# A change to a kernel

A Trainium2 kernel in raw Bass. Each change is traced through the code before it is run; then its result is given, and at the end why.

## The inputs

From the reference program:

~~~python
kernel_name = 'mk_macaron_d2_jaxref_r8_5c6e75'
~~~

The reference program's inputs, by name, type and shape:

~~~text
L0_attn_x: float32 [8, 512, 128]
L0_attn_A: float32 [32, 32]
L0_attn_Bm: float32 [32, 32]
L0_attn_C: float32 [128, 32]
L0_attn_D: float32 [128]
L0_attn_W_in: float32 [32, 128]
L0_attn_b_in: float32 [32]
L0_ffn_gate_w: float32 [8, 128]
L0_ffn_w1: float32 [8, 128, 512]
L0_ffn_b1: float32 [8, 512]
L0_ffn_w2: float32 [8, 512, 128]
L0_ffn_b2: float32 [8, 128]
L1_attn_w_qkv: float32 [128, 384]
L1_attn_w_out: float32 [128, 128]
L1_ffn_ln_gamma: float32 [128]
L1_ffn_ln_beta: float32 [128]
L1_ffn_mu: float32 [128, 16, 16]
L1_ffn_scale: float32 [1]
L1_ffn_w1: float32 [16, 128, 32]
L1_ffn_b1: float32 [16, 32]
L1_ffn_w2: float32 [16, 32, 128]
L1_ffn_b2: float32 [16, 128]
~~~

## The kernel

This version passes the check below. Parts that the changes do not touch are left out, as marked.

~~~python
from contextlib import ExitStack
import concourse.bass as bass
import numpy as np
from concourse import mybir
F32 = mybir.dt.float32
BF16 = mybir.dt.bfloat16
I32 = mybir.dt.int32
ALU = mybir.AluOpType
ACT = mybir.ActivationFunctionType
AX = mybir.AxisListType
P = 128
B, S, D = 8, 512, 128
T = B * S // P
TB = S // P
N = 32
NJ = P // N
LEVELS = 9
E, F = 8, 512
FC = F // P
ROWS = T + E - 1
# ... lines 21 to 25 left out
STACK = DH * len(Q_PART)
# ... lines 27 to 34 left out
C_ALL = C_ONE + 256
R_COS, R_SIN, R_MQ, R_MK, R_ALL = 0, S, 2 * S, 2 * S + P, 2 * S + 2 * P
def shape_constants():
# ... lines 38 to 40 left out
    c[:, C_EM:C_EM + E * T] = np.repeat(np.arange(E) - E, T)
# ... lines 42 to 65 left out
class Chain:
    def __init__(self, engine, sem, n=0):
        self.engine, self.sem, self.n = engine, sem, n
    def mark(self, instruction):
        instruction.then_inc(self.sem, 1)
        self.n += 1
    def sync(self):
        self.engine.wait_ge(self.sem, self.n)
    def __call__(self, instruction):
        self.mark(instruction)
        self.sync()
def build(nc, a, consts, rotary, out, xhat_dram, yrow_dram, stages="fsf"):
    ctx = ExitStack()
    with ctx:
        def sb(name, shape, dt=F32):
            return ctx.enter_context(nc.sbuf_tensor(name, shape, dt))
        def sem(name):
            return ctx.enter_context(nc.semaphore(name))
        psum = ctx.enter_context(nc.psum_tensor("psum", [P, 8 * 512], F32))
        bank = [psum[:, 512 * i:512 * i + 512] for i in range(8)]
        psum_pair = [psum[:, 1024 * i + 1024:1024 * i + 2048] for i in range(2)]
        x = sb("x", [P, T, D])
        cst = sb("cst", [P, C_ALL])
        ident = cst[:, C_ID:C_ID + P]
# ... lines 90 to 95 left out
        xh = sb("xh", [P, 8, D])
# ... lines 97 to 108 left out
        w1 = arena2[:, 0:4096].rearrange("p (e f) -> p e f", e=E)
        w2 = arena2[:, 4096:8192].rearrange("p (e c d) -> p e c d", e=E, c=FC)
        b1rows = arena2[:, 8192:10240].bitcast(BF16)
        b2rows = arena2[:, 10240:10752].bitcast(BF16)
# ... lines 113 to 115 left out
        gateT = sb("gateT", [P, E])
        gate_rows = arena4[0:E, 6400:6400 + D]
        r_log = carve(arena4, 0, (E, T))
        r_exp = carve(arena4, 256, (E, T))
        r_eq = carve(arena4, 512, (E, T))
        r_one = carve(arena4, 768, (E, T))
        r_onebf = carve(arena4, 5840, (E, T), BF16)
        r_tot = carve(arena4, 1024, (E, T))
        r_scan = carve(arena4, 1280, (E, T))
        r_t = carve(arena4, 1536, (8, T))
        r_e = sb("r_e", [P, 8, E])
        r_ti = sb("r_ti", [P, 3, T], I32)
        r_ei = sb("r_ei", [P, 2, E], I32)
        expert_cmp = carve(arena4, 5248, (ROWS, E))[0:1]
# ... lines 130 to 137 left out
        xg = carve(arena4, 1792, (AHEAD, D))
# ... lines 139 to 141 left out
        yg = carve(arena4, 4864, (3, D))
        yback = arena[:, 0:T * D].rearrange("p (t d) -> p t d", t=T)
        win_rows = arena3[0:N, 9600:9728]
        win_z = carve(arena3, 8448, (NJ, P))
        bm_rows = carve(arena3, 9472, (NJ, N))[0:N]
        bm_diag = arena3[:, 9216:9344]
        c_rows = carve(arena3, 9344, (NJ, N))
        c_diag = carve(arena3, 7936, (NJ, D))
        b_in = sb("b_in", [P, 1])
        d_rep = arena3[:, 9728:9856]
        a_pow = carve(arena3, 6144, (LEVELS, 64 + P))
        a_powT = carve(arena3, 8960, (2, P))
# ... lines 154 to 157 left out
        gamma = sb("gamma", [P, D])
        beta = sb("beta", [P, D])
        mscale = sb("mscale", [P, 1])
        mw1 = sb("mw1", [P, ME, MH])
        mw2 = sb("mw2", [P, MG, D])
        mb1 = sb("mb1", [P, MG])
        mb2 = sb("mb2", [P, 2, D])
        xn = carve(arena3, 0, (T, D))
        square = carve(arena4, 0, (8, D))
# ... lines 167 to 170 left out
        slot_in = carve(arena2, 10240, (2, D))
# ... lines 172 to 184 left out
        ident_bf = sb("ident_bf", [P, P], BF16)
        wqkv = sb("wqkv", [P, 3 * D])
        wqk = sb("wqk", [P, 4, P])
        wout = sb("wout", [P, D])
        q_stack = [carve(arena, 4096 * i, (H, S), BF16) for i in range(2)]
        k_stack = [carve(arena2, 4096 * i, (H, S), BF16) for i in range(2)]
        prob_e = [carve(arena3, TB * E_LEN * i, (TB, E_LEN)) for i in range(2)]
        v_aug = [carve(arena4, 2048 * i, (TB, H, 32)) for i in range(2)]
        o_t = [carve(arena4, 4096 + 2048 * i, (TB, S)) for i in range(2)]
        raw = sb("raw", [P, 2, S])
        rope = carve(arena2, 8192, (2, S))
        cut = sb("cut", [P, 2, 3, S], BF16)
        neg_m = sb("neg_m", [P, 2, TB, H])
        m_left = sb("m_left", [P, TB, DH])
        m_cut = sb("m_cut", [P, 2, TB, 3, H // 2], BF16)
        m_rows = carve(arena2, 10240, (2, S), BF16)[0:3 * H // 2]
        o_den = sb("o_den", [P, H])
        o_tok = carve(arena2, 9216, (TB, D))
        o_hd = arena2[:, 9728:9728 + S]
        attw_in, att_w = sem("attw_in"), sem("att_w")
        mixw_in, mix_set = sem("mixw_in"), [sem(f"mix_set{i}") for i in range(4)]
        x_in = [sem(f"x_in{i}") for i in range(4)]
        cst_in, w1_in, w2_in, bias_in, biasrow_in = (sem(n) for n in (
            "cst_in", "w1_in", "w2_in", "bias_in", "biasrow_in"))
# ... lines 209 to 215 stand in the diff
            if "a" in stages:
                sp.dma_start(rot[:], rotary).then_inc(attw_in, 16)
                sp.dma_start(wqkv[:], a["L1_attn_w_qkv"]).then_inc(attw_in, 16)
                sp.dma_start(wout[:], a["L1_attn_w_out"]).then_inc(attw_in, 16)
            if "m" in stages:
                sp.dma_start(mu[:], a["L1_ffn_mu"].rearrange("d e s -> d (e s)")).then_inc(mixw_in, 16)
                sp.dma_start(gamma[:], a["L1_ffn_ln_gamma"].partition_broadcast(P)).then_inc(mixw_in, 16)
                sp.dma_start(beta[:], a["L1_ffn_ln_beta"].partition_broadcast(P)).then_inc(mixw_in, 16)
                sp.dma_start(mscale[:], a["L1_ffn_scale"].partition_broadcast(P)).then_inc(mixw_in, 16)
                sp.dma_start(mw1[:], a["L1_ffn_w1"].rearrange("e d h -> d e h")).then_inc(mixw_in, 16)
                for q in range(MG):
                    sp.dma_start(mw2[MH * q:MH * q + MH], a["L1_ffn_w2"].rearrange("(g q) h d -> q h g d", q=MG)[q]).then_inc(mixw_in, 16)
                    sp.dma_start(mb1[MH * q:MH * q + MH], a["L1_ffn_b1"].rearrange("(g q) h -> q h g", q=MG)[q],
                                 allow_slow_non_contiguous=True).then_inc(mixw_in, 16)
                for e in range(ME):
                    h, r = e // 8, MS * (e % 8)
# ... lines 232 to 238 stand in the diff
                mix_loads(sp)
                return
            sp.dma_start(bsplit[:, 0, 0, :], a["L0_ffn_b1"].rearrange("e f -> (e f)").rearrange("(p i) -> p i", p=P)).then_inc(bias_in, 16)
            sp.dma_start(bsplit[:, 1, 0, 0:8], a["L0_ffn_b2"].rearrange("e f -> (e f)").rearrange("(p i) -> p i", p=P)).then_inc(bias_in, 16)
            mix_loads(sp)
            sp.dma_start(w1[:], a["L0_ffn_w1"].rearrange("e d f -> d e f")).then_inc(w1_in, 16)
            sp.wait_ge(bias_cut, 1)
            sp.wait_ge(rows_zeroed, 2)
            for r in range(3):
# ... lines 248 to 253 stand in the diff
                for j in range(NJ):
                    act.dma_start(bm_rows[:, j, :], a["L0_attn_Bm"]).then_inc(scanw_in, 16)
                    act.dma_start(c_rows[:, j, :], a["L0_attn_C"]).then_inc(scanw_in, 16)
                    act.dma_start(b_in[N * j:N * j + N, :], a["L0_attn_b_in"].rearrange("(n o) -> n o", o=1)).then_inc(scanw_in, 16)
                act.dma_start(d_rep[:], a["L0_attn_D"].partition_broadcast(P)).then_inc(scanw_in, 16)
                act.wait_ge(zeroed, 1)
                for j in range(NJ):
# ... lines 261 to 274 stand in the diff
            nc.vector.tensor_copy(iota_bf[:], cst[:, C_IOTA:C_IOTA + P])
            nc.vector.memset(ones_bf[:], 1.0)
            chain(nc.vector.memset(ones3[:], 0.0))
            nc.vector.memset(ones3[0:3, :], 1.0).then_inc(bf_ready, 1)
            if "f" in stages:
                dve.wait_ge(bias_in, 32)
            for w, n in ((0, 32), (1, 8)) if "f" in stages else ():
                v, left = bsplit[:, w, 0, 0:n], bsplit[:, w, 1, 0:n]
                part = [bparts[:, w, r, 0:n] for r in range(3)]
                chain(nc.vector.tensor_copy(part[0], v))
                chain(nc.vector.tensor_tensor(left, v, part[0], ALU.subtract))
# ... lines 286 to 327 stand in the diff
        stats_chain = Chain(None, sem("stats_v"))
        taken = set()
        def stats_take(dve, n, g):
            if n == len(stages) or ("take", n, g) in taken:
                return
            taken.add(("take", n, g))
            stats_chain.engine = dve
            if n == 0:
                dve.wait_ge(x_in[g], 16)
            else:
                dve.wait_ge(x_done[n], GT * g + GT)
            for t in range(GT * g, GT * g + GT):
                nc.vector.bn_stats(half_stats[:, t, :], x[:, t, :]).then_inc(stat_sem, 1)
            dve.wait_ge(stat_sem, T * n + GT * g + GT)
            c = slice(GT * g, GT * g + GT)
            me, m2e, mo, m2o = (half_stats[:, c, k] for k in (1, 2, 4, 5))
            nc.vector.tensor_tensor(st[:, 2, c], me, mo, ALU.add)
            nc.vector.tensor_tensor(st[:, 3, c], me, mo, ALU.subtract)
            stats_chain(nc.vector.tensor_tensor(st[:, 4, c], m2e, m2o, ALU.add))
            nc.vector.tensor_scalar(mean[:, c], st[:, 2, c], 0.5, None, ALU.mult)
            stats_chain(nc.vector.scalar_tensor_tensor(st[:, 5, c], st[:, 3, c], float(P // 4), st[:, 3, c], ALU.mult, ALU.mult))
            stats_chain(nc.vector.tensor_tensor(st[:, 6, c], st[:, 4, c], st[:, 5, c], ALU.add))
            scale, shift = ((1.0 + EPS) / P, EPS * EPS) if stages[n] == "m" else (1.0 / P, EPS)
            nc.vector.tensor_scalar(st[:, 7, c], st[:, 6, c], scale, shift, ALU.mult, ALU.add).then_inc(var_sem, 1)
        def stats_root(act, n, g):
            if n == len(stages) or ("root", n, g) in taken:
                return
            taken.add(("root", n, g))
            c = slice(GT * g, GT * g + GT)
            act.wait_ge(var_sem, GROUPS * n + g + 1)
            nc.scalar.activation(st[:, 8, c], st[:, 7, c], ACT.Sqrt).then_inc(root_sem, 1)
        def stats_finish(dve, n, g):
            if n == len(stages) or ("finish", n, g) in taken:
                return
            taken.add(("finish", n, g))
            c = slice(GT * g, GT * g + GT)
# ... lines 364 to 372 left out
        def normalise_scalar(act, n, s, at, copy_to, stored=None, stored_at=None):
            def tiles(g):
                act.wait_ge(ready_sem, GROUPS * n + g + 1)
                for r in range(GT):
# ... lines 377 to 380 left out
                    t = slice(GT * g + r, GT * g + r + 1)
                    nc.scalar.activation(xh[:, r, :], x[:, GT * g + r, :], ACT.Identity, bias=shift_by[:, t],
                                         scale=rstd[:, t]).then_inc(s["normed"], 1)
                for h in range(2):
                    act.wait_ge(s["turned"], at["turned"] + GT * g + TB * h + TB)
                    nc.scalar.copy(xT[:, h, :], bank[h][:]).then_inc(s["xT_ready"], 1)
            stats_root(act, n, 0)
            for g in range(1, GROUPS):
                stats_root(act, n, g)
                tiles(g - 1)
            tiles(GROUPS - 1)
        FFN_COUNTS = dict(v=0, normed=T, turned=T, xT_ready=B, gated=B, log_ready=1, exp_ready=1,
                          one_ready=1, ranked=1, hot_ready=1, inverted=1, rows_ready=1, expert_ready=1, g_turned=ROWS,
                          xgT=ROWS, h_mm=ROWS, h_relu=ROWS, h_turned=ROWS, hT_ready=ROWS, y_mm=ROWS, y_ready=ROWS)
        RING_COUNTS = dict(stored=[16 * 4] * 2, gathered=[16 * len(range(i, ROWS, AHEAD)) for i in range(AHEAD)],
                           scattered=[16 * len(range(i, ROWS, 3)) for i in range(3)], back=[16] * 4)
        ffn_sems = {k: sem(f"f_{k}") for k in FFN_COUNTS}
        ffn_rings = {k: [sem(f"f_{k}{i}") for i in range(len(v))] for k, v in RING_COUNTS.items()}
        chains = {"f": 0, "m": 0}
        def ffn(n):
            s, at = ffn_sems, {k: v * stages[:n].count("f") for k, v in FFN_COUNTS.items()}
            stored, gathered, scattered, back = (ffn_rings[k] for k in RING_COUNTS)
            for k, counts in RING_COUNTS.items():
                at[k] = [v * stages[:n].count("f") for v in counts]
            def sync(sp):
                rows = xhat_dram.rearrange("(t p) d -> p t d", p=P)
                with sp.Fori(0, 4) as i:
                    for h in range(2):
                        sp.wait_ge(s["normed"], at["normed"] + 8 * i + 4 * h + 4)
                        sp.dma_start(rows[:, bass.ds(8 * i + 4 * h, 4), :], xh[:, 4 * h:4 * h + 4, :]).then_inc(stored[h], 16)
                for q in range(3):
                    sp.wait_ge(scattered[q], at["scattered"][q] + 16 * (ROWS // 3))
                for q in range(4):
                    sp.dma_start(yback[:, 8 * q:8 * q + 8, :],
                                 yrow_dram.rearrange("(t p) d -> p t d", p=P)[:, 8 * q:8 * q + 8, :]).then_inc(back[q], 16)
            def vector(dve):
                chain = Chain(dve, s["v"], chains["f"])
                dve.wait_ge(s["gated"], at["gated"] + B)
                chain(nc.vector.tensor_copy(r_log[:], bank[2][:, 0:T * E].rearrange("p (t e) -> p e t", e=E)))
                by_token = lambda v: v.rearrange("p e t -> p t e")
                over_e = lambda v: v.unsqueeze(1).to_broadcast([P, E, T])
                over_t = lambda v: v.unsqueeze(2).to_broadcast([P, E, T])
                top, esum, prob, first, dest, lane, row = (r_t[:, k, :] for k in range(7))
                em = cst[:, C_EM:C_EM + E * T].rearrange("p (e t) -> p e t", e=E)
                chain(nc.vector.tensor_reduce(top, by_token(r_log[:]), AX.X, ALU.max))
                nc.vector.tensor_tensor(r_exp[:], r_log[:], over_e(top), ALU.subtract).then_inc(s["log_ready"], 1)
                chain(nc.vector.tensor_tensor(r_eq[:], r_log[:], over_e(top), ALU.is_equal))
                chain(nc.vector.tensor_tensor(r_scan[:], r_eq[:], em, ALU.mult))
                chain(nc.vector.tensor_reduce(first, by_token(r_scan[:]), AX.X, ALU.min))
                chain(nc.vector.tensor_tensor(r_one[:], em, over_e(first), ALU.is_equal))
                nc.vector.tensor_copy(r_onebf[:], r_one[:]).then_inc(s["one_ready"], 1)
                dve.wait_ge(s["exp_ready"], at["exp_ready"] + 1)
                chain(nc.vector.tensor_reduce(esum, by_token(r_log[:]), AX.X, ALU.add))
                chain(nc.vector.reciprocal(prob, esum))
                chain(nc.vector.tensor_scalar(prob, prob, 0.5, None, ALU.mult))
                dve.wait_ge(s["ranked"], at["ranked"] + 1)
                chain(nc.vector.tensor_copy(r_tot[:], bank[3][:, 256:512].rearrange("p (e t) -> p e t", e=E)))
                flat = lambda v: v.rearrange("p e t -> p (e t)")
                one = cst[:, C_ONE:C_ONE + 256]
# ... lines 440 to 445 left out
                nc.vector.tensor_tensor_scan(tiles_to, one[:, 0:E], tiles, 0.0, ALU.mult, ALU.add)
                chain(nc.vector.tensor_tensor_scan(cnt_to, one[:, 0:E], cnt, 0.0, ALU.mult, ALU.add))
# ... lines 448 to 464 left out
                ramp = cst[:, C_TILE:C_TILE + ROWS].unsqueeze(1).to_broadcast([P, T, ROWS])
                tcol = cst[:, C_TCOL:C_TCOL + T].unsqueeze(2).to_broadcast([P, T, ROWS])
                chain(nc.vector.tensor_tensor(tile_hot[:, 2], ramp, row.unsqueeze(2).to_broadcast([P, T, ROWS]), ALU.is_equal))
                nc.vector.tensor_tensor(tile_hot[:, 0], tile_hot[:, 2], tcol, ALU.mult)
                nc.vector.tensor_scalar(tile_hot[:, 1], tile_hot[:, 2], cst[:, C_P1:C_P1 + 1], None, ALU.mult).then_inc(s["hot_ready"], 1)
                ends = r_e[0:1, 2, :].unsqueeze(1).to_broadcast([1, ROWS, E])
                tile_no = cst[0:1, C_TILE:C_TILE + ROWS].unsqueeze(2).to_broadcast([1, ROWS, E])
                chain(nc.vector.tensor_tensor(expert_cmp[:], ends, tile_no, ALU.is_le))
                chain(nc.vector.tensor_reduce(expert_f[:], expert_cmp[:], AX.X, ALU.add))
                nc.vector.tensor_scalar(expert_of[:], expert_f[:], float(E - 1), None, ALU.min).then_inc(s["expert_ready"], 1)
# ... lines 475 to 483 left out
                    dve.wait_ge(s["h_turned"], at["h_turned"] + j + 1)
                    nc.vector.tensor_copy(hidT[:, k % 2].rearrange("p c m -> p (c m)"), bank[4 + k % 2][:]).then_inc(s["hT_ready"], 1)
                def result(j, k, used):
                    dve.wait_ge(s["y_mm"], at["y_mm"] + j + 1)
                    if later(used):
                        dve.wait_ge(scattered[k % 3], at["scattered"][k % 3] + used)
                    nc.vector.tensor_copy(yg[:, k % 3, :], bank[6 + k % 2][:, 0:D]).then_inc(s["y_ready"], 1)
                def six(i):
                    for k in range(6):
                        hidden(6 * i + k + 1, k + 1)
                        result(6 * i + k, k, 16 * (2 * i + k // 3))
                hidden(0, 0)
                peeled(dve, 0, 6, six)
                for j in range(36, ROWS):
                    if j + 1 < ROWS:
                        hidden(j + 1, j + 1)
                    result(j, j, 16 * (j // 3))
                for g in range(GROUPS):
                    dve.wait_ge(back[g], at["back"][g] + 16)
                    for t in range(GT * g, GT * g + GT):
                        nc.vector.scalar_tensor_tensor(x[:, t, :], yback[:, t, :], prob[:, t:t + 1], x[:, t, :],
                                                       ALU.mult, ALU.add).then_inc(x_done[n + 1], 1)
                    stats_after(dve, n + 1, g)
            def scalar(act):
# ... lines 508 to 513 stand in the diff
                def relu(j, k):
                    act.wait_ge(s["h_mm"], at["h_mm"] + j + 1)
                    nc.scalar.activation(hid[:, k % 2, :], bank[2 + k % 2][:], ACT.Relu).then_inc(s["h_relu"], 1)
                tokens(0, 0)
                with act.Fori(0, 6) as i:
                    for k in range(6):
                        tokens(6 * i + k + 1, k + 1)
                        relu(6 * i + k, k)
                for j in range(36, ROWS):
                    if j + 1 < ROWS:
                        tokens(j + 1, j + 1)
                    relu(j, j)
            def tensor(pe):
                if n == stages.index("f"):
                    pe.wait_ge(placed_w, 1)
                with pe.Fori(0, 4) as i:
                    for h in range(2):
                        for k in range(TB):
                            pe.wait_ge(s["normed"], at["normed"] + 8 * i + 4 * h + k + 1)
                            pe.transpose(bank[h][:, k * P:k * P + P], xh[:, 4 * h + k, :], ident).then_inc(s["turned"], 1)
                    for h in range(2):
                        pe.wait_ge(s["xT_ready"], at["xT_ready"] + 2 * i + h + 1)
                        for k in range(TB):
                            last = pe.matmul(bank[2][:, bass.ds((8 * i + 4 * h + k) * E, E)], xT[:, h, k * P:k * P + P],
                                             gateT[:], start=True, stop=True)
                        last.then_inc(s["gated"], 1)
                pe.wait_ge(bf_ready, 1)
                pe.wait_ge(s["one_ready"], at["one_ready"] + 1)
# ... lines 542 to 547 stand in the diff
                last.then_inc(s["inverted"], 1)
                pe.wait_ge(s["rows_ready"], at["rows_ready"] + 1)
                pe.wait_ge(s["expert_ready"], at["expert_ready"] + 1)
                pe.wait_ge(w1_in, 16)
                pe.wait_ge(w2_in, 16)
                pe.wait_ge(biasrow_in, 16 * 6)
                def turn_in(j, k, have):
                    pe.wait_ge(gathered[k % AHEAD], at["gathered"][k % AHEAD] + have)
                    pe.transpose(bank[k % 2][:, 0:P], xg[:, k % AHEAD, :], ident).then_inc(s["g_turned"], 1)
                def up(j, k):
                    e = pe.value_load(expert_of[0:1, bass.ds(j, 1)], min_val=0, max_val=E - 1)
                    pe.wait_ge(s["xgT"], at["xgT"] + j + 1)
                    pe.matmul(bank[2 + k % 2][:], ones3[:], b1rows[:, bass.ds(e * F, F)], start=True, stop=False)
                    pe.matmul(bank[2 + k % 2][:], xgT[:, k % 2, :], w1[:, bass.ds(e, 1), :], start=False, stop=True).then_inc(s["h_mm"], 1)
                def turn_hidden(j, k):
                    pe.wait_ge(s["h_relu"], at["h_relu"] + j + 1)
                    for c in range(FC):
                        last = pe.transpose(bank[4 + k % 2][:, c * P:c * P + P], hid[:, k % 2, c * P:c * P + P], ident)
                    last.then_inc(s["h_turned"], 1)
                def down(j, k):
                    e = pe.value_load(expert_of[0:1, bass.ds(j, 1)], min_val=0, max_val=E - 1)
                    pe.wait_ge(s["hT_ready"], at["hT_ready"] + j + 1)
                    if later(j):
                        pe.wait_ge(s["y_ready"], at["y_ready"] + j)
                    pe.matmul(bank[6 + k % 2][:, 0:D], ones3[:], b2rows[:, bass.ds(e * D, D)], start=True, stop=False)
                    for c in range(FC):
                        last = pe.matmul(bank[6 + k % 2][:, 0:D], hidT[:, k % 2, c, :], w2[:, bass.ds(e, 1), c, :],
# ... lines 575 to 612 left out
        def scan(n):
            s = {k: sem(f"s{n}_{k}") for k in (
                "v normed turned xT_ready u_mm u_kept ub_mm level_mm level_done d_added y_mm").split()}
            at = dict.fromkeys(s, 0)
            def vector(dve):
                chain = Chain(dve, s["v"])
# ... lines 619 to 621 left out
                for l in range(LEVELS):
# ... lines 623 to 635 left out
            def gpsimd(pool):
                pool.wait_ge(scanw_in, 16 * (2 + 3 * NJ))
                with pool.Fori(0, B) as b:
                    pool.wait_ge(s["normed"], TB * b + TB)
                    tiles = x[:, bass.ds(TB * b, TB), :]
                    pool.tensor_tensor(tiles, tiles, d_rep[:].unsqueeze(1).to_broadcast([P, TB, D]), ALU.add).then_inc(s["d_added"], 1)
            def scalar(act):
                normalise_scalar(act, n, s, at, xT)
                act.wait_ge(scanw_in, 16 * (2 + 3 * NJ))
# ... lines 645 to 647 left out
            def tensor(pe):
                for g in range(2):
                    with pe.Fori(0, 2) as i:
                        for h in range(2):
                            for k in range(TB):
                                pe.wait_ge(s["normed"], 16 * g + 8 * i + 4 * h + k + 1)
                                pe.transpose(bank[h][:, k * P:k * P + P], xh[:, 4 * h + k, :], ident).then_inc(s["turned"], 1)
                        for h in range(2):
                            pe.wait_ge(s["xT_ready"], 4 * g + 2 * i + h + 1)
                            for k in range(TB):
                                last = pe.matmul(bank[2 + g][:, bass.ds((2 * i + h) * P, P)], win_z[:, k, :],
                                                 xT[:, h, k * P:k * P + P], start=(k == 0), stop=(k == TB - 1))
                            last.then_inc(s["u_mm"], 1)
                for g in range(2):
                    pe.wait_ge(s["u_kept"], g + 1)
                    pe.matmul(bank[4 + g][:], bm_diag[:], half(u1, g), start=True, stop=True).then_inc(s["ub_mm"], 1)
                for l in range(LEVELS):
                    step = 1 << l
                    for g in range(2):
# ... lines 667 to 669 left out
                        if step < P:
                            pe.matmul(to[:, :, step:], a_pow[:, l, 64:], h[:, :, 0:P - step], start=True, stop=True)
                            last = pe.matmul(to[:, :, 0:step], a_pow[:, l, 32:160], h[:, :, P - step:], start=True, stop=True)
                        else:
                            shift = N * step // P
                            last = pe.matmul(to, a_pow[:, l, 64 - shift:192 - shift], h, start=True, stop=True)
                        last.then_inc(s["level_mm"], 1)
                for b in range(B):
                    if b == 0:
                        pe.wait_ge(s["level_done"], 2 * LEVELS + 1)
                    if b == 3:
                        pe.wait_ge(s["level_done"], 2 * LEVELS + 2)
                    if b >= 4:
                        pe.wait_ge(x_done[n + 1], TB * (b - 3))
                    pe.matmul(bank[4 + b % 4][:], state[:, b, :], c_diag[:].rearrange("p j d -> p (j d)"), start=True, stop=True).then_inc(s["y_mm"], 1)
# ... lines 685 to 690 left out
        mix_sems = {k: sem(f"m_{k}") for k in MIX_COUNTS}
# ... lines 692 to 699 left out
        def mix(n):
            s, at = mix_sems, {k: v * stages[:n].count("m") for k, v in MIX_COUNTS.items()}
            def vector(dve):
                chain = Chain(dve, s["v"], chains["m"])
                if n == stages.index("m"):
# ... lines 705 to 708 left out
                def unit_of(g):
                    c = slice(GT * g, GT * g + GT)
# ... lines 711 to 742 left out
                def keep_in(b):
                    dve.wait_ge(s["in_mm"], at["in_mm"] + b + 1)
                    dve.wait_ge(s["weights"], at["weights"] + b + 1)
                    for j in range(2):
                        nc.vector.tensor_scalar(slot_in[:, j, :], bank[1][:, j * D:j * D + D], inv_d[:, bass.ds(b, 1), j:j + 1], None,
# ... lines 748 to 766 left out
                for h in range(2):
                    for j in range(2):
                        dve.wait_ge(s["out_mm"], at["out_mm"] + 2 * h + j + 1)
                        nc.vector.tensor_tensor(slot_out[:, h, 4 * j:4 * j + 4, :], bank[2 + 2 * h + j][:].rearrange("p (b d) -> p b d", b=4),
                                                mb2[:, h, :].unsqueeze(1).to_broadcast([P, 4, D]), ALU.add).then_inc(s["out_kept"], 1)
                for b in range(B):
                    dve.wait_ge(s["y_mm"], at["y_mm"] + b + 1)
                    for k in range(TB):
                        t = TB * b + k
                        nc.vector.scalar_tensor_tensor(x[:, t, :], bank[Y_BANK[b % 4]][:, k * D:k * D + D], inv_c[:, t:t + 1], x[:, t, :],
# ... lines 777 to 780 left out
            def gpsimd(pool):
                def units(b):
# ... lines 783 to 785 left out
                    tiles = slice(TB * b, TB * b + TB)
                    if b >= 2:
                        pool.wait_ge(s["turned"], at["turned"] + TB * (b - 1))
                    pool.tensor_tensor(xh[:, TB * h:TB * h + TB, :], xn[:, tiles, :], st[:, 4, tiles].unsqueeze(2).to_broadcast([P, TB, D]),
# ... lines 790 to 793 left out
            def scalar(act):
                def squares(g):
# ... lines 796 to 800 left out
                    c = slice(GT * g, GT * g + GT)
                    nc.scalar.activation(st[:, 2, c], st[:, 5, c], ACT.Sqrt).then_inc(s["norm_sqrt"], 1)
                def copy_xT(b, h):
                    act.wait_ge(s["turned"], at["turned"] + TB * b + TB)
                    nc.scalar.copy(xT[:, h, :], bank[0][:]).then_inc(s["xT_ready"], 1)
# ... lines 806 to 816 left out
                def keep_c(b):
                    act.wait_ge(s["turn_c0"], at["turn_c0"] + b + 1)
                    nc.scalar.copy(combT[:, 0, bass.ds(b, 1), :], bank[6][:]).then_inc(s["kept_c0"], 1)
                def keep_d(b, h):
                    act.wait_ge(s["turn_d0"], at["turn_d0"] + b + 1)
                    nc.scalar.copy(disp[:, h, 0:2, :].rearrange("p k s -> p (k s)"), bank[6][:]).then_inc(s["kept_d0"], 1)
                def keep_slots(b):
                    act.wait_ge(s["in_turned"], at["in_turned"] + b + 1)
                    nc.scalar.copy(slotT[:, :, bass.ds(b, 1), :], bank[1][:, SLOTS:].rearrange("p (e s) -> p e s", e=ME)).then_inc(s["slotT"], 1)
# ... lines 826 to 835 left out
                if n == stages.index("m"):
# ... lines 837 to 852 left out
                for g in range(MG):
                    act.wait_ge(s["h_mm"], at["h_mm"] + g + 1)
                    for q in range(MG):
                        r = slice(MH * q, MH * q + MH)
                        nc.scalar.activation(hid_diag[r, g, :, q, :], bank[g % 2][r, 0:P].rearrange("p (b s) -> p b s", b=B), ACT.Gelu,
                                             bias=mb1[r, g:g + 1]).then_inc(s["h_gelu"], 1)
            def tensor(pe):
                if n == stages.index("m"):
                    pe.wait_ge(mix_set[0], 1)
                    pe.matmul(bank[0][:, 0:SLOTS], cst[:, C_ONE:C_ONE + P], mu_t[:, 0], start=True, stop=True).then_inc(mix_set[1], 1)
                    pe.wait_ge(mix_set[3], 1)
                def turn_tokens(b, h):
# ... lines 865 to 867 left out
                    for k in range(TB):
                        pe.transpose(bank[0][:, k * P:k * P + P], xh[:, TB * h + k, :], ident).then_inc(s["turned"], 1)
# ... lines 870 to 883 left out
                def turn_c(b, h):
                    pe.wait_ge(s["exp_c"], at["exp_c"] + TB * b + TB)
                    for j in range(2):
                        if later(b):
                            pe.wait_ge(s[f"kept_d{j}"], at[f"kept_d{j}"] + b)
                        for k in range(TB):
                            last = pe.transpose(bank[6 + j][:, k * P:k * P + P], comb[:, h, k, j * P:j * P + P], ident)
                        last.then_inc(s[f"turn_c{j}"], 1)
                def turn_d(b, h):
                    pe.wait_ge(s["exp_d"], at["exp_d"] + 2 * b + 2)
                    for m in range(2):
                        pe.wait_ge(s[f"kept_c{m}"], at[f"kept_c{m}"] + b + 1)
                        for k in range(2):
                            for j in range(2):
                                c = SLOTS * k + P * j
                                last = pe.transpose(bank[6 + m][:, c:c + P], disp_s[:, h, j, (2 * m + k) * P:(2 * m + k + 1) * P], ident)
                        last.then_inc(s[f"turn_d{m}"], 1)
                def slots_in(b, h):
                    for m in range(2):
                        pe.wait_ge(s[f"kept_d{m}"], at[f"kept_d{m}"] + b + 1)
                    for j in range(2):
                        for k in range(TB):
                            last = pe.matmul(bank[1][:, j * D:j * D + D], disp[:, h, k, j * P:j * P + P], xn[:, bass.ds(TB * b + k, 1), :],
                                             start=(k == 0), stop=(k == TB - 1))
                    last.then_inc(s["in_mm"], 1)
                def turn_slots(b):
# ... lines 910 to 912 left out
                    for j in range(2):
                        last = pe.transpose(bank[1][:, SLOTS + j * P:SLOTS + j * P + P], slot_in[:, j, :], ident)
# ... lines 915 to 947 left out
                for h in range(2):
                    pe.wait_ge(s["h_gelu"], at["h_gelu"] + MG * (2 * h + 2))
                    for j in range(2):
                        for b in range(4 * j, 4 * j + 4):
                            for g in (2 * h, 2 * h + 1):
                                r = 64 * (g % 2)
                                last = pe.matmul(bank[2 + 2 * h + j][r:r + 64, (b % 4) * D:(b % 4) * D + D],
# ... lines 955 to 957 left out
                for b in range(B):
                    if b >= 4:
                        pe.wait_ge(x_done[n + 1], TB * (b - 3))
                    for k in range(TB):
                        for j in range(2):
                            last = pe.matmul(bank[Y_BANK[b % 4]][:, k * D:k * D + D], combT[:, j, b, k * P:k * P + P], slot_out[:, j, b, :],
# ... lines 964 to 966 left out
        def attention(n):
            s = {k: sem(f"a{n}_{k}") for k in (
                "v normed misc_mm misc_read rope_v parts max_mm max_read exp_mm "
                "prob values sums_mm sums_read m_cut m_rows den set_up rope_read tick".split())}
            stack_in = [sem(f"a{n}_stack_in{i}") for i in range(2)]
            m_in = [sem(f"a{n}_m_in{i}") for i in range(2)]
# ... lines 973 to 1022 left out
            def tensor(pe):
                pe.wait_ge(att_w, 1)
                def step_(i, par, step, m):
# ... lines 1026 to 1029 left out
                    if step == "xt":
                        for k in range(TB):
                            pe.wait_ge(s["normed"], TB * (i + 1) + k + 1)
                            last = pe.transpose(to[:, k * P:k * P + P], xh[:, 4 * nxt + k, :], ident)
                    elif step[0] == "p":
                        last = pe.matmul(to[:], wqk[:, int(step[1]), :], xT[:, nxt, :], start=True, stop=True)
                    elif step == "v":
                        for k in range(TB):
                            last = pe.matmul(to[:, k * P:k * P + P], xT[:, par, k * P:k * P + P], wqkv[:, 2 * D:], start=True, stop=True)
# ... lines 1039 to 1044 left out
                    elif step[0] == "n":
                        pe.wait_ge(s["sums_read"], TB * (i - 1))
                        k = int(step[1])
                        for g in range(TB):
                            last = pe.transpose(to[:, g * P:g * P + P], o_t[par][:, g, k * P:k * P + P], ident)
                    elif step == "to":
                        for k in range(TB):
                            last = pe.transpose(to[:, k * P:k * P + P], o_tok[:, k, :], ident)
# ... lines 1053 to 1070 left out
                def exponents(i, par, hh, which):
                    prev = 1 - par
                    rows = STACK + 3
                    if hh % HALF == 0:
                        pe.wait_ge(m_in[hh // HALF], 16 * i)
                    for kind, h, u in UNITS[hh][which:which + 1]:
# ... lines 1077 to 1080 left out
                        for head, k, to in (((h, 0, bank[b0][:]), (h, 1, bank[b0 + 1][:, 0:3 * P]), (h, 3, bank[b0 + 1][:, 3 * P:])) if kind == "a"
                                            else ((h - 1, 2, bank[b0][:, 0:2 * P]), (h, 2, bank[b0][:, 2 * P:]))):
                            pe.matmul(to, k_stack[prev][0:rows, head, k * P:k * P + P], q_stack[prev][0:rows, head, k * P:], start=True, stop=False)
# ... lines 1084 to 1109 left out
            def vector(dve):
                chain = Chain(dve, s["v"])
                if n == stages.index("a"):
                    dve.wait_ge(attw_in, 48)
                    nc.vector.tensor_copy(ident_bf[:], ident)
                    nc.vector.tensor_copy(mask_q[:], rot[:, R_MQ:R_MQ + P])
                    nc.vector.tensor_copy(mask_k[:], rot[:, R_MK:R_MK + P])
                    for m in range(2):
                        w = wqkv[:, m * D:m * D + D].rearrange("p (a h d) -> p a d h", a=2, d=DH)
                        to = [wqk[:, 2 * m + r, :].rearrange("p (a d h) -> p a d h", a=2, d=DH) for r in range(2)]
                        lo, hi = slice(0, DH // 2), slice(DH // 2, DH)
# ... lines 1121 to 1125 left out
                def body(i, par):
                    for hh in range(H):
                        if maxing(i):
# ... lines 1129 to 1135 left out
                            if hh % HALF == HALF - 1:
# ... lines 1137 to 1148 left out
                                dve.sem_inc(s["m_cut"], 1)
                        for step, m in odd_jobs(i, hh):
                            if step[0] == "m":
# ... lines 1152 to 1158 left out
                                dve.sem_inc(s["misc_read"], 1)
# ... lines 1160 to 1168 left out
                            elif step == "wo":
# ... lines 1170 to 1173 left out
                                dve.sem_inc(s["misc_read"], 1)
# ... lines 1175 to 1203 left out
            def scalar(act):
# ... lines 1205 to 1207 left out
                def body(i, par):
# ... lines 1209 to 1212 left out
                    for hh in range(H):
# ... lines 1214 to 1235 left out
                        for b, g, number in groups(i, hh):
                            vpar = par if g == 3 else 1 - par
                            act.wait_ge(s["sums_mm"], number + 1)
                            nc.scalar.copy(o_t[vpar][:, g, :], bank[6][:]).then_inc(s["sums_read"], 1)
                        for step, m in odd_jobs(i, hh):
                            if step == "xt":
                                act.wait_ge(s["misc_mm"], m + 1)
                                nc.scalar.copy(xT[:, nxt, :], bank[7][:]).then_inc(s["misc_read"], 1)
                            elif step[0] == "p":
# ... lines 1245 to 1248 left out
                                nc.scalar.copy(raw[:, r % 2, :], bank[7][:]).then_inc(s["misc_read"], 1)
                            elif step == "v":
                                act.wait_ge(s["misc_mm"], m + 1)
                                act.wait_ge(s["set_up"], 6)
                                nc.scalar.copy(v_aug[par][:, :, :, 0:DH], bank[7][:].rearrange("p (k h d) -> p k h d", k=TB, h=H)).then_inc(s["values"], 1)
                                act.wait_ge(s["values"], i + 1)
                                act.sem_inc(s["misc_read"], 1)
                            elif step == "to":
                                act.wait_ge(s["misc_mm"], m + 1)
                                nc.scalar.copy(o_hd[:], bank[7][:]).then_inc(s["misc_read"], 1)
                turns(act, body)
            def gpsimd(pool):
                if n and stages[n - 1] == "m":
                    pool.wait_ge(mix_sems["h_mm"], MG * stages[:n].count("m"))
                elif n:
                    pool.wait_ge(x_done[n], T)
                pool.wait_ge(zeroed, 2)
                setup = Chain(pool, s["set_up"])
# ... lines 1267 to 1277 left out
            def rotate(pool, issue, b):
                for m in range(2):
# ... lines 1280 to 1287 left out
                    pool.sem_inc(s["rope_read"], 1)
# ... lines 1289 to 1293 left out
                    pool.sem_inc(s["tick"], 1)
# ... lines 1295 to 1298 left out
                    pool.sem_inc(s["tick"], 1)
# ... lines 1300 to 1303 left out
                pool.sem_inc(s["parts"], 1)
# ... lines 1305 to 1321 left out
                    if maxing(i):
                        maximum(i, par, 0)
                    if active(i, "xt"):
                        for half in range(2):
                            stack(i + 1, 1 - par, half)
                turns(sp, body)
            return dict(sync=sync, vector=vector, scalar=scalar, tensor=tensor, gpsimd=gpsimd)
        kinds = {"f": ffn, "s": scan, "m": mix, "a": attention}
        parts = [kinds[k](n) for n, k in enumerate(stages)]
        block = ctx.enter_context(nc.Block())
        @block.sync
        def _(sp):
            load_sync(sp)
            for part in parts:
                part["sync"](sp)
            to = out.rearrange("b (k p) d -> p (b k) d", p=P)
            for g in range(GROUPS):
                sp.wait_ge(x_done[len(stages)], GT * g + GT)
                sp.dma_start(to[:, GT * g:GT * g + GT, :], x[:, GT * g:GT * g + GT, :]).then_inc(stored_out, 16)
            sp.wait_ge(stored_out, 16 * GROUPS)
        @block.scalar
        def _(act):
            load_scalar(act)
            for part in parts:
# ... lines 1346 to 1354 stand in the diff
        def _(pool):
            setup_gpsimd(pool)
            for part in parts:
                part["gpsimd"](pool)
        @block.tensor
        def _(pe):
            setup_tensor(pe)
            for part in parts:
                part["tensor"](pe)
STAGES = "fsfmam"
def kernel(**inputs):
    import concourse.bacc as bacc
    from concourse.bass_utils import run_bass_kernel_spmd
    nc = bacc.Bacc("TRN2", target_bir_lowering=False, num_devices=1)
    arrays = {f"in_{k}": np.ascontiguousarray(v) for k, v in inputs.items()}
    arrays["in_consts"] = shape_constants()
    arrays["in_rotary"] = rotary_constants()
    ap = {k: nc.dram_tensor(k, v.shape, F32, kind="ExternalInput").ap() for k, v in arrays.items()}
    out = nc.dram_tensor("out", (B, S, D), F32, kind="ExternalOutput").ap()
    xhat_dram = nc.dram_tensor("xhat_rows", (B * S, D), F32).ap()
    yrow_dram = nc.dram_tensor("result_rows", (B * S, D), F32).ap()
    build(nc, {k[3:]: v for k, v in ap.items()}, ap["in_consts"], ap["in_rotary"], out, xhat_dram, yrow_dram, STAGES)
    return run_bass_kernel_spmd(nc, [arrays], core_ids=[0]).results[0]["out"]
~~~

## The check

Each version is built for the chip and then run in the instruction-level simulator with its race detector on. The run must end, and the outputs must be finite and agree with the reference within bounds. A version can fail by a data race, a semaphore race, a deadlock, NaN or inf, wrong values, a read of memory that it has not written, or a refusal by the build. The simulator fills memory that was never written with NaN and refuses most reads of bytes that still belong to an earlier tile.

## Change 1, to the kernel above

~~~diff
--- before.py
+++ after.py
@@ -209,7 +209,7 @@
         gate_in, scanw_in, a_in = sem("gate_in"), sem("scanw_in"), sem("a_in")
         bf_ready, zeroed, bias_cut, turned_w, placed_w = (sem(n) for n in (
             "bf_ready", "zeroed", "bias_cut", "turned_w", "placed_w"))
-        pow_mm, pow_kept = sem("pow_mm"), sem("pow_kept")
+        pow_mm, pow_kept, scan_kept = sem("pow_mm"), sem("pow_kept"), sem("scan_kept")
         stored_out, rows_zeroed = sem("stored_out"), sem("rows_zeroed")
         x_done = [sem(f"x_done{i}") for i in range(len(stages) + 1)]
         def mix_loads(sp):
@@ -232,7 +232,6 @@
                     sp.dma_start(mb2[r:r + MS, h, :], a["L1_ffn_b2"][e].partition_broadcast(MS)).then_inc(mixw_in, 16)
         def load_sync(sp):
             xin = a["L0_attn_x"].rearrange("b (k p) d -> p (b k) d", p=P)
-            sp.dma_start(cst[:], consts).then_inc(cst_in, 16)
             for i in range(4):
                 sp.dma_start(x[:, 8 * i:8 * i + 8, :], xin[:, 8 * i:8 * i + 8, :]).then_inc(x_in[i], 16)
             if "f" not in stages:
@@ -248,6 +247,7 @@
                 sp.dma_start(b1rows[r:r + 1, :], bparts[:, 0, r, :]).then_inc(biasrow_in, 16)
                 sp.dma_start(b2rows[r:r + 1, :], bparts[:, 1, r, 0:8]).then_inc(biasrow_in, 16)
         def load_scalar(act):
+            act.dma_start(cst[:], consts).then_inc(cst_in, 16)
             act.dma_start(gate_rows[:], a["L0_ffn_gate_w"]).then_inc(gate_in, 16)
             if "s" in stages:
                 act.dma_start(win_rows[:], a["L0_attn_W_in"]).then_inc(scanw_in, 16)
@@ -261,14 +261,16 @@
                     act.dma_start(a_pow[N * j:N * j + N, 0, 64 + N * j:64 + N * j + N], a["L0_attn_A"]).then_inc(a_in, 16)
             if "f" in stages:
                 act.dma_start(w2[:], a["L0_ffn_w2"].rearrange("e (c f) d -> f e c d", f=P)).then_inc(w2_in, 16)
+            act.wait_ge(turned_w, 1)
+            nc.scalar.copy(gateT[:], bank[0][:, 0:E]).then_inc(placed_w, 1)
         def setup_gpsimd(pool):
-            if "f" in stages:
-                pool.memset(b1rows[:], 0.0).then_inc(rows_zeroed, 1)
-                pool.memset(b2rows[:], 0.0).then_inc(rows_zeroed, 1)
             pool.memset(a_pow[:], 0.0).then_inc(zeroed, 1)
             pool.memset(win_z[:], 0.0)
             pool.memset(bm_diag[:], 0.0)
             pool.memset(c_diag[:], 0.0).then_inc(zeroed, 1)
+            if "f" in stages:
+                pool.memset(b1rows[:], 0.0).then_inc(rows_zeroed, 1)
+                pool.memset(b2rows[:], 0.0).then_inc(rows_zeroed, 1)
         def setup_vector(dve, chain):
             dve.wait_ge(cst_in, 16)
             nc.vector.tensor_copy(tri[:], cst[:, C_TRI:C_TRI + P])
@@ -286,42 +288,41 @@
                 chain(nc.vector.tensor_copy(part[1], left))
                 chain(nc.vector.tensor_tensor(part[2], left, part[1], ALU.subtract))
             dve.sem_inc(bias_cut, 1)
-            dve.wait_ge(turned_w, 1)
-            chain(nc.vector.tensor_copy(gateT[:], bank[0][:, 0:E]))
-            dve.sem_inc(placed_w, 1)
-            if "s" in stages:
-                dve.wait_ge(zeroed, 2)
-                dve.wait_ge(turned_w, 2)
-                for j in range(NJ):
-                    rows, cols = slice(N * j, N * j + N), slice(N * j, N * j + N)
-                    chain(nc.vector.tensor_copy(win_z[:, j, cols], bank[1][:, 0:N]))
-                    chain(nc.vector.tensor_copy(bm_diag[rows, cols], bank[1][rows, 128:128 + N]))
-                    chain(nc.vector.tensor_copy(c_diag[rows, j, :], bank[1][rows, 256:256 + D]))
-                chain(nc.vector.tensor_copy(a_powT[:, 0, :], bank[1][:, 384:512]))
-                dve.sem_inc(placed_w, 1)
-                for l in range(1, LEVELS):
-                    dve.wait_ge(pow_mm, l)
-                    chain(nc.vector.tensor_copy(a_pow[:, l, 64:], bank[2 + l % 2][:, 0:P]))
-                    chain(nc.vector.tensor_copy(a_powT[:, l % 2, :], bank[2 + l % 2][:, P:2 * P]))
-                    dve.sem_inc(pow_kept, 1)
+        def scan_setup_scalar(act):
+            keep = Chain(act, scan_kept)
+            act.wait_ge(zeroed, 2)
+            act.wait_ge(turned_w, 2)
+            for j in range(NJ):
+                rows = cols = slice(N * j, N * j + N)
+                keep.mark(nc.scalar.copy(win_z[:, j, cols], bank[4][:, 0:N]))
+                keep.mark(nc.scalar.copy(bm_diag[rows, cols], bank[4][rows, 128:128 + N]))
+                keep.mark(nc.scalar.copy(c_diag[rows, j, :], bank[4][rows, 256:256 + D]))
+            keep(nc.scalar.copy(a_powT[:, 0, :], bank[4][:, 384:512]))
+            act.sem_inc(placed_w, 1)
+            for l in range(1, LEVELS):
+                act.wait_ge(pow_mm, l)
+                keep.mark(nc.scalar.copy(a_pow[:, l, 64:], bank[5 + l % 2][:, 0:P]))
+                keep(nc.scalar.copy(a_powT[:, l % 2, :], bank[5 + l % 2][:, P:2 * P]))
+                act.sem_inc(pow_kept, 1)
         def setup_tensor(pe):
             pe.wait_ge(cst_in, 16)
             pe.wait_ge(gate_in, 16)
             pe.transpose(bank[0][:, 0:E], gate_rows[:], ident[0:E, 0:E]).then_inc(turned_w, 1)
-            if "s" in stages:
-                pe.wait_ge(scanw_in, 16 * (2 + 3 * NJ))
-                pe.wait_ge(a_in, 16 * NJ)
-                pe.transpose(bank[1][:, 0:N], win_rows[:], ident[0:N, 0:N])
-                pe.transpose(bank[1][:, 128:128 + N], bm_rows[:].rearrange("m j n -> m (j n)"), ident[0:N, 0:N])
-                pe.transpose(bank[1][:, 256:256 + D], c_rows[:].rearrange("m j n -> m (j n)"), ident)
-                pe.transpose(bank[1][:, 384:512], a_pow[:, 0, 64:], ident).then_inc(turned_w, 1)
-                pe.wait_ge(placed_w, 2)
-                for l in range(1, LEVELS):
-                    if l > 1:
-                        pe.wait_ge(pow_kept, l - 1)
-                    last, lastT = a_pow[:, l - 1, 64:], a_powT[:, (l - 1) % 2, :]
-                    pe.matmul(bank[2 + l % 2][:, 0:P], lastT, last, start=True, stop=True)
-                    pe.matmul(bank[2 + l % 2][:, P:2 * P], last, lastT, start=True, stop=True).then_inc(pow_mm, 1)
+        def scan_setup_tensor(pe):
+            pe.wait_ge(scanw_in, 16 * (2 + 3 * NJ))
+            pe.wait_ge(a_in, 16 * NJ)
+            pe.transpose(bank[4][:, 0:N], win_rows[:], ident[0:N, 0:N])
+            pe.transpose(bank[4][:, 128:128 + N], bm_rows[:].rearrange("m j n -> m (j n)"), ident[0:N, 0:N])
+            pe.transpose(bank[4][:, 256:256 + D], c_rows[:].rearrange("m j n -> m (j n)"), ident)
+            pe.transpose(bank[4][:, 384:512], a_pow[:, 0, 64:], ident).then_inc(turned_w, 1)
+            pe.wait_ge(placed_w, 2)
+            for l in range(1, LEVELS):
+                if l > 1:
+                    pe.wait_ge(pow_kept, l - 1)
+                last, lastT = a_pow[:, l - 1, 64:], a_powT[:, (l - 1) % 2, :]
+                pe.matmul(bank[5 + l % 2][:, 0:P], lastT, last, start=True, stop=True)
+                pe.matmul(bank[5 + l % 2][:, P:2 * P], last, lastT, start=True, stop=True).then_inc(pow_mm, 1)
+            pe.wait_ge(pow_kept, LEVELS - 1)
         GT = 8
         GROUPS = T // GT
         stat_sem, var_sem, root_sem, ready_sem = sem("stat"), sem("var"), sem("root"), sem("ready")
@@ -508,6 +509,8 @@
                 normalise_scalar(act, n, s, at, xT, stored, at["stored"])
                 act.wait_ge(s["one_ready"], at["one_ready"] + 1)
                 nc.scalar.activation(r_log[:], r_exp[:], ACT.Exp).then_inc(s["exp_ready"], 1)
+                if n == 0 and "s" in stages:
+                    scan_setup_scalar(act)
                 def tokens(j, k):
                     act.wait_ge(s["g_turned"], at["g_turned"] + j + 1)
                     nc.scalar.copy(xgT[:, k % 2, :], bank[k % 2][:, 0:P]).then_inc(s["xgT"], 1)
@@ -542,6 +545,8 @@
                 one_hot = r_onebf[:].rearrange("p e t -> p (e t)")
                 pe.matmul(bank[3][:, 0:256], tri[:], one_hot, start=True, stop=True)
                 pe.matmul(bank[3][:, 256:512], ones_bf[:], one_hot, start=True, stop=True).then_inc(s["ranked"], 1)
+                if n == 0 and "s" in stages:
+                    scan_setup_tensor(pe)
                 pe.wait_ge(s["hot_ready"], at["hot_ready"] + 1)
                 for t in range(T):
                     last = pe.matmul(bank[2][:, 0:2 * ROWS], lane_hot[:, t, :], tile_hot[:, 0:2, t, :], start=(t == 0), stop=(t == T - 1))
@@ -1346,9 +1351,9 @@
                 part["scalar"](act)
         @block.vector
         def _(dve):
-            setup_vector(dve, Chain(dve, sem("setup_v")))
             for g in range(GROUPS):
                 stats_after(dve, 0, g)
+            setup_vector(dve, Chain(dve, sem("setup_v")))
             for part in parts:
                 part["vector"](dve)
         @block.gpsimd
~~~

### Trace

1. The hunks in order.
 - Semaphores: `scan_kept` is added next to `pow_mm` and `pow_kept`.
 - `load_sync`: the `cst` DMA (`cst_in`) leaves the SP queue.
 - `load_scalar` head: the same DMA becomes the first ACT instruction.
 - `load_scalar` tail: ACT waits `turned_w` 1 and copies `bank[0][:, 0:E]` to `gateT`, incrementing `placed_w`.
 - `setup_gpsimd`: the memsets of `b1rows` and `b2rows` (`rows_zeroed`) move behind those of `a_pow`, `win_z`, `bm_diag` and `c_diag` (`zeroed`).
 - `setup_vector`: it loses the gate copy and the scan weight copies. The scan weight copies become `scan_setup_scalar` on ACT, using banks 4, 5 and 6.
 - `setup_tensor`: its scan part becomes `scan_setup_tensor`, using the same banks.
 - ffn `scalar`: it calls `scan_setup_scalar` after the Exp when n == 0.
 - ffn `tensor`: it calls `scan_setup_tensor` after `ranked` when n == 0.
 - `@block.vector`: `setup_vector` now follows the four `stats_after(dve, 0, g)`.

2. `cst` on ACT. The readers PE and DVE both wait `cst_in` 16 (`pe.wait_ge(cst_in, 16)`, `dve.wait_ge(cst_in, 16)`). The increment is 16 from one DMA, and the Trainium skill on DMA says the full 16 means all data landed. The printed part of `stats_take` names no `cst`. Closed for the printed readers.

3. `gateT`. PE waits `cst_in` and `gate_in`, transposes into bank 0, and increments `turned_w` to 1. ACT waits 1, copies, and raises `placed_w` to 1. PE in ffn 0 does `pe.wait_ge(placed_w, 1)` before its first transpose into bank 0, so the bank is not rewritten under the copy. That wait also covers the later read of `gateT`. PE's part needs nothing from DVE, and ACT's earlier `act.wait_ge(zeroed, 1)` needs only the first Pool memset. Closed, with no cycle here.

4. Pool order. `zeroed` reaches 1 after `a_pow` and 2 after `c_diag`. `rows_zeroed` reaches 2 later, and SP still has `sp.wait_ge(rows_zeroed, 2)` before writing the `b1rows` rows. Pool waits for nothing here. Closed.

5. Scan setup on PE and ACT. PE writes bank 4 with four transposes, and `turned_w` becomes 2. ACT waits 2 and `zeroed` 2, then makes 4 × 3 marked copies and one synced copy. `scan_kept` is 13, so all are complete before `act.sem_inc(placed_w, 1)` makes it 2.
 - For l=1, PE waits `placed_w` 2 and writes bank 6; `pow_mm` is 1. ACT copies level 1 and `a_powT` slot 1, synced at 15; `pow_kept` is 1.
 - For l=2, PE waits `pow_kept` 1 and uses bank 5.
 - For l=8, PE waits 7 and uses bank 5. ACT ends with `pow_kept` 8, and PE's final wait is `LEVELS - 1` = 8.
 Bank 5 or 6 returns two levels later, behind `pow_kept` of the level before. ACT may read PSUM and write SBUF. Partition slices start at 0, 32, 64 and 96. The banks differ from bank 3, which DVE reads after `ranked`, and from bank 2. This closes as far as printed.

6. The move of `setup_vector`. The increments it still owns are `bf_ready` and `dve.sem_inc(bias_cut, 1)`. The question is whether anything that `stats_after(dve, 0, 0..3)` waits for needs one of these.
 SP runs `load_sync(sp)` before any part, and in it stands `sp.wait_ge(bias_cut, 1)`. Thus none of ffn 0's `sp.dma_start(rows[...], xh[...]).then_inc(stored[h], 16)` is issued before DVE has passed all four `stats_after` calls.

7. What the fourth statistics group needs. The body of `stats_after` and the end of `stats_finish` are left out. What can be deduced is this: DVE's next code after setup is ffn 0 `vector`, whose first wait is `dve.wait_ge(s["gated"], at["gated"] + B)`, i.e. 8. `gated` 8 needs all 32 `normed`, hence ACT's `act.wait_ge(ready_sem, 4)` for group 3. Setup raises no `ready_sem`. So in a passing program the finish of group 3 must lie within the `stats_after` calls. It needs the root `st[:, 8, c]` of group 3, made by ACT with `.then_inc(root_sem, 1)`.

8. ACT's order in `normalise_scalar`:
 - `stats_root(0)`;
 - g=1: `stats_root(1)`, `tiles(0)`;
 - g=2: `stats_root(2)`, `tiles(1)`;
 - g=3: `stats_root(3)`, `tiles(2)`;
 - then `tiles(3)`.
 So the root of group 3 follows `tiles(1)` on the ACT queue, which the Trainium skill on PSUM calls strict FIFO.

9. Does `tiles(1)` need a store? `tiles(0)` writes `xh[:, 0..7, :]`, and `tiles(1)` writes the same eight slots. SP reads `xh[:, 0:4]` and `xh[:, 4:8]` by DMA for group 0. The function receives `stored` and `at["stored"]`, and no printed line uses them. The lines that would, 377 to 380, sit inside the `r` loop before the write and are left out. Without a wait there the base version would overwrite `xh` under an unordered DMA read: `turned` orders only the PE read. The passing version was race-checked, so the wait on `stored[h]` of 16 for group 1 must be among them.

10. The cycle by values. `ready_sem` 1 arrives, and ACT normalises group 0; `normed` is 8. PE transposes, ACT copies `xT`, and `gated` reaches 2. ACT does root 2, then stops in `tiles(1)` with `stored[0]` at 0 and 16 wanted. SP stands at `bias_cut` 0. DVE has at most finished groups 0 to 2 and stands on `root_sem` for group 3, which ACT would give only after `tiles(1)`. `bias_cut` is raised only after DVE leaves that wait. ACT waits on SP, SP on DVE, and DVE on ACT. Before the change, `setup_vector` ran first and `bias_cut` needed none of this, which kept the cycle open.

11. Could the scan parts or `bf_ready` fail earlier? PE's `bf_ready` wait comes after all four groups, and the scan parts are later still, so neither is reached. Up to the stall, the live accesses are the loads, the Pool memsets, the gate copy (step 3) and group 0. No unordered pair shows among the printed lines.

12. Weighing. The only fault found is the three-engine cycle of step 10. It does not depend on timing. It rests on one unprinted wait, which the eight-slot reuse of `xh` and the passed `stored` arguments make necessary. The forecast is that the run stops with ACT, SP and DVE waiting on each other during the first ffn's normalisation.

Verdict before the run: it deadlocks (chance of passing: 4 in 100).

### Result

The version deadlocked.

~~~text
DeadlockException: Deadlock detected!
simulate(): machine quiescent with 23 timeline(s) still parked — deadlock:
  core 0 I-2449: parked on SemWait { wait: SyncWait { sync_type: semaphore, id: 138, ant_name: Some("root"), wait_mode: sem_ge_imm, wait_value: Some(4), wait_reg: None }, receive_overhead_ns: 7 }
  core 0 I-448: parked on SemWait { wait: SyncWait { sync_type: semaphore, id: 162, ant_name: Some("f_stored0"), wait_mode: sem_ge_imm, wait_value: Some(16), wait_reg: None }, receive_overhead_ns: 8 }
[cut]
~~~

## Trying a fix

Step 10 found this cycle. The wait on `root` for 4 is DVE's in `stats_after(dve, 0, 3)`, and `f_stored0` for 16 is ACT's in `tiles(1)`. SP's line is cut. Calling `setup_vector` before group 3 raises `bias_cut` in time and keeps three groups ahead.

~~~diff
--- before.py
+++ after.py
@@ -1353,6 +1353,7 @@
         def _(dve):
             for g in range(GROUPS):
+                if g == GROUPS - 1:
+                    setup_vector(dve, Chain(dve, sem("setup_v")))
                 stats_after(dve, 0, g)
-            setup_vector(dve, Chain(dve, sem("setup_v")))
             for part in parts:
                 part["vector"](dve)
~~~

Groups 0 to 2 need `root` up to 3, which ACT gives before `tiles(1)`. DVE then needs only `cst_in` 16 and `bias_in` 32, raises `bias_cut`, and SP can store group 0. No count or space changes. The remaining risk is what the stall hid: the later scan setup reads `win_rows`, `bm_rows` and `c_rows`, and a left-out buffer may share their bytes during the first ffn. Passing is likely. Chance of passing: 82 in 100.

The patched version passed the check.

The pass confirms that `bias_cut` now comes in time; the patched version was not run on a chip. It cures the fault and gives up group 3's statistics ahead of setup. That groups 0 to 2 ask at most `root` 3 was inferred from left-out lines. "DVE then needs only" is false: `chain` also waits on `setup_v`. SP also needs `rows_zeroed` 2. SP could wait for `bias_cut` and store the bias rows between ffn 0's store loop and its `scattered` waits.

## Why change 1 failed

The deciding rule comes from the code: an engine passes its waits in program order, so an increment placed behind a wait cannot help to satisfy that wait through another queue. Before the change, DVE ran `setup_vector` first, and nothing in it depended on the normalisation. A chip would hang too: the Trainium skill on debugging hangs names an unsatisfiable set of semaphore waits as a cause.

The trace in hindsight. The forecast was right, and by the true cause. Steps 6 to 10 decided it, and step 10's values agree with the message.

Step 6 has one wrong detail: "The increments it still owns are `bf_ready` and `dve.sem_inc(bias_cut, 1)`" leaves out the `chain` increments on `setup_v`. They are waited on only by that chain, so the cycle stands.

Steps 7 and 9 inferred the root wait and the `stored` wait from unprinted lines, and the message shows both waits. Step 12 says that the forecast "rests on one unprinted wait", but it rests on these two. Step 11's list of live accesses is too short: DVE's statistics of the later groups and roots 1 and 2 also run before the stall, which does not touch the cycle.

No second fault was named, and the patched version's pass showed none behind the first. SP's place at `bias_cut` is read from the code.

To carry over. When a setup block is moved behind other work on one engine, list every semaphore it raises and check whether another queue waits for one of them ahead of something the moved-up work needs in turn, here `bias_cut` on SP ahead of the `xh` stores.
